# A change to a kernel

A Trainium2 kernel in raw Bass. Each change is traced through the code before it is run; then its result is given, and at the end why.

## The inputs

From the reference program:

~~~python
kernel_name = 'mk_decoder_preln_d1_seqx_r8_f0fbf6'
~~~

The reference program's inputs, by name, type and shape:

~~~text
x: float32 [4, 512, 128]
ctx_1024: float32 [4, 77, 128]
L0_attn_W_query: float32 [128, 128]
L0_attn_W_key: float32 [128, 128]
L0_attn_W_value: float32 [128, 128]
L0_xattn_fm_w: float32 [8, 8]
L0_xattn_fm_b: float32 [8]
L0_xattn_fc_w: float32 [128, 256]
L0_xattn_fc_b: float32 [128]
L0_ffn_Wqkv: float32 [6, 128, 3072]
L0_ffn_q_scale: float32 [6, 64]
L0_ffn_k_scale: float32 [6, 64]
L0_ffn_Wo: float32 [6, 1024, 128]
L0_ffn_ln_g: float32 [6, 128]
L0_ffn_ln_b: float32 [6, 128]
L0_ffn_W1: float32 [6, 128, 682]
L0_ffn_b1: float32 [6, 682]
L0_ffn_W2: float32 [6, 341, 128]
L0_ffn_b2: float32 [6, 128]
~~~

## The kernel

This version passes the check below. Parts that the changes do not touch are left out, as marked.

~~~python
from contextlib import ExitStack
import numpy as np
import concourse.bass as bass
from concourse import mybir
ALU = mybir.AluOpType
ACT = mybir.ActivationFunctionType
AX = mybir.AxisListType
F32 = mybir.dt.float32
F32R = mybir.dt.float32r
I32 = mybir.dt.int32
P = 128
D = 128
BATCH, SEQ = 4, 512
GPB = SEQ // P
DEPTH = 6
NIT = DEPTH * BATCH
HEADS, DH = 16, 64
INNER = HEADS * DH
# ... lines 19 to 22 left out
CTX = 77
XH, XE, XF = 16, 8, 16
ATT_SCALE = 1.0 / float(np.sqrt(128.0))
NEG = -1e30
RSQRT_MAGIC = float(0x5F3759DF)
LN_EPS = 1e-5
# ... lines 29 to 31 left out
def rotary_tables():
# ... lines 33 to 37 left out
    base = ((half + f(0.4 * DH)) / f(1.4 * DH)).astype(f)
    power = ((t - SEQ // 2) / f(WIN // 2)).astype(f)
    scale = np.power(base[None, :].astype(np.float64), power[:, None].astype(np.float64))
    cos, sin = np.cos(ang), np.sin(ang)
    kinds = []
    for s in (8.0 * scale, 1.0 / scale):
        kinds.append(np.concatenate([cos * s, cos * s], 1))
        kinds.append(np.concatenate([sin * s, -sin * s], 1))
    tab = np.stack(kinds, 1).astype(f)
    return np.ascontiguousarray(tab.reshape(GPB, P, 4, DH).transpose(1, 2, 0, 3))
def window_masks():
    m = np.zeros((2, P, 2, 64), np.float32)
    q = np.arange(WIN)[:, None]
    c = np.arange(WIN)[None, :]
    blk = np.concatenate([np.where(c >= q, 0.0, NEG), np.where(c <= q, 0.0, NEG)], 1)
    for first in range(2):
        for hp in range(2):
            for wpar in range(2):
                rows = slice(hp * 64 + wpar * 32, hp * 64 + wpar * 32 + 32)
                for half in range(2):
                    b = blk.copy()
                    if first and half == 0 and wpar == 0:
                        b[:, :WIN] = NEG
                    m[first, rows, half, :] = b
    return np.ascontiguousarray(m.reshape(2, P, P).transpose(1, 0, 2))
# ... lines 63 to 70 stand in the diff
    if isinstance(value, int) and value <= 0:
        return
    eng.wait_ge(semaphore, value)
def rsqrt_guess(v, y, w):
    return v.tensor_scalar(y.bitcast(I32), w.bitcast(I32), -0.5, RSQRT_MAGIC, ALU.mult, ALU.add)
def rsqrt_step(v, n, y, w, t):
    if n == 0:
        return v.scalar_tensor_tensor(out=t, in0=y, scalar=-0.5, in1=y, op0=ALU.mult, op1=ALU.mult)
    if n == 1:
        return v.tensor_tensor(t, t, w, ALU.mult)
    return v.scalar_tensor_tensor(out=y, in0=t, scalar=1.5, in1=y, op0=ALU.add, op1=ALU.mult)
def bcast(ap, axis, n):
    u = ap.unsqueeze(axis)
    shape = list(u.shape)
    shape[axis] = n
    return u.broadcast_to(shape)
def rows(dram, n):
    return bass.AP(tensor=dram.tensor, offset=dram.offset, ap=[[0, n]] + [list(x) for x in dram.ap])
def decoder(nc, a, out):
    with ExitStack() as ctx:
        def sb(name, shape, dt=F32):
            return ctx.enter_context(nc.sbuf_tensor(name, shape, dt))
        k = dict(
            bank=[ctx.enter_context(nc.psum_tensor(f"bank{i}", [P, 512], F32)) for i in range(8)],
# ... lines 95 to 101 stand in the diff
            mask=sb("mask", [P, 2, P]),
            w_hi=nc.dram_tensor("proj_w_high", [DEPTH, P, 3 * INNER], F32, kind="Internal").ap(),
            w_lo=nc.dram_tensor("proj_w_low", [DEPTH, P, 3 * INNER], F32, kind="Internal").ap(),
            rot=sb("rot", [P, DEPTH, 4, GPB * DH]),
        )
        with ExitStack() as part:
# ... lines 108 to 134 stand in the diff
    raw = sb("raw", [P, 3, INNER])
# ... lines 136 to 149 stand in the diff
    mqk = sb("mqk", [P, P])
    wvT = sb("wvT", [P, P])
    cx = sb("cx", [CTX, BATCH, D])
    cxs = sb("cxs", [CTX, D])
# ... lines 154 to 161 stand in the diff
    va = sb("va", [P, GPB, D])
    eq = sb("eq", [P, 2, SEQ])
    pa = sb("pa", [P, 2, SEQ])
    paT = sb("paT", [P, 2, SEQ])
# ... lines 166 to 184 stand in the diff
    s_pv, s_att = sem("pv_made"), sem("att_added")
# ... lines 186 to 223 stand in the diff
                    sp.dma_start(raw[:, c, :], a["L0_ffn_Wqkv"][layer, :, INNER * c:INNER * (c + 1)]).then_inc(s_raw[c], 16)
                for c in range(3):
                    sp.wait_ge(s_low, 3 * layer + (c + 1))
# ... lines 227 to 281 stand in the diff
                for i in range(GPB):
                    pe.matmul(bank[3 + i][:, 0:P * (i + 1)], qp[:, P * i:P * i + P], xnT[:, 0:P * (i + 1)],
                              start=True, stop=True).then_inc(s_sc, 1)
                pe.wait_ge(s_va, cnt(b, 1, 1))
                for i in range(GPB):
                    pe.wait_ge(s_pa, cnt(b, GPB, i + 1))
                    if i >= 2:
                        pe.wait_ge(s_paT, cnt(b, GPB, i - 1))
                    tb = bank[7] if i % 2 == 0 else bank[1]
                    for c in range(i + 1):
                        last = pe.transpose(tb[:, P * c:P * c + P], pa[:, i % 2, P * c:P * c + P], ident[:, :])
                    last.then_inc(s_paT_p, 1)
                    pe.wait_ge(s_paT, cnt(b, GPB, i + 1))
                    if i >= 2:
                        pe.wait_ge(s_att, cnt(b, GPB, i - 1))
                    for c in range(i + 1):
# ... lines 298 to 384 stand in the diff
                    if i >= 2:
                        act.wait_ge(s_paT_p, cnt(b, GPB, i - 1))
                    act.activation(pa[:, i % 2, 0:w], bank[3 + i][:, 0:w], ACT.Exp, bias=amax[:, i:i + 1],
                                   scale=ATT_SCALE, accum_out=asum[:, i:i + 1]).then_inc(s_pa, 1)
                    act.wait_ge(s_paT_p, cnt(b, GPB, i + 1))
                    if i >= 2:
# ... lines 391 to 429 stand in the diff
            def link(ins, wait=True):
                links[0] += 1
# ... lines 432 to 452 stand in the diff
                    link(dve.reciprocal(ainv[:, i:i + 1], asum[:, i:i + 1]))
# ... lines 454 to 470 stand in the diff
                        link(dve.tensor_reduce(xmax[:, n % 2, :], sc, AX.X, ALU.max))
                        if n >= 2:
                            dve.wait_ge(s_xp, cnt(b, N, n - 1))
                        dve.tensor_tensor(xd[:, n % 2, :].rearrange("p (h s) -> p h s", h=4), sc,
# ... lines 475 to 504 stand in the diff
        return part.enter_context(nc.sbuf_tensor(name, shape, dt))
    def sem(name):
        return part.enter_context(nc.semaphore(name))
    xT = sb("xT", [P, 2, SEQ + 1], F32R)
    xs = sb("xs", [P, 2, D])
    xs_part = sb("xs_part", [P, 2, 2, D], F32R)
    w_hi = sb("w_hi", [P, 3 * INNER], F32R)
    w_lo = sb("w_lo", [P, 3 * INNER], F32R)
    wo = sb("wo", [P, PAIRS, D])
    w1 = sb("w1", [P, 2 * FF])
    w2 = sb("w2", [P, 3, D])
    lng = sb("lng", [P, 1])
    lnb = sb("lnb", [P, 1])
    b1c = sb("b1c", [P, 6])
# ... lines 519 to 542 left out
    st = sb("st", [P, GPB, 6])
    mv = sb("mv", [P, GPB, 2])
    lw = sb("lw", [P, 3, GPB])
# ... lines 546 to 555 left out
    s = {key: sem(name) for key, name in names.items()}
# ... lines 557 to 573 left out
    shifted = [sem(f"values_shifted_{j}") for j in range(GPB)]
# ... lines 575 to 581 left out
        for it in range(FIRST_LOOP):
# ... lines 583 to 585 left out
        for it in (NIT, NIT + 1):
            body(it)
    with nc.Block() as block:
        @block.sync
        def _(sp):
            def load(layer, part_no):
                cols = slice(INNER * part_no, INNER * (part_no + 1))
                for dst, src in ((w_hi, k["w_hi"]), (w_lo, k["w_lo"])):
                    sp.dma_start(dst[:, cols].bitcast(F32), src[layer, :, cols]).then_inc(s[("wq_in", "wk_in", "wv_in")[part_no]], 16)
            def load_wo(layer):
                sp.dma_start(wo[:, :, :], w_d["Wo"][layer, :, :].rearrange("(c p) d -> p c d", p=P)).then_inc(s["wo_in"], 16)
            def load_ffn(layer):
                sp.dma_start(w1[:, :], w_d["W1"][layer, :, :]).then_inc(s["wf_in"], 16)
                w2_d = w_d["W2"][layer, :, :]
                sp.dma_start(w2[:, 0:2, :], w2_d[0:2 * P, :].rearrange("(c p) d -> p c d", p=P)).then_inc(s["wf_in"], 16)
                lo, m = FCH[2]
                sp.dma_start(w2[0:m, 2, :], w2_d[lo:lo + m, :]).then_inc(s["wf_in"], 16)
                col = lambda v, n: v.rearrange("(p o) -> p o", o=1)
                sp.dma_start(lng[:, :], col(w_d["ln_g"][layer, :], 1)).then_inc(s["wf_in"], 16)
                sp.dma_start(lnb[:, :], col(w_d["ln_b"][layer, :], 1)).then_inc(s["wf_in"], 16)
                b1 = w_d["b1"][layer, :]
                for n in range(2):
                    sp.dma_start(b1c[:, 3 * n:3 * n + 2],
                                 b1[FF * n:FF * n + 2 * P].rearrange("(c p) -> p c", p=P)).then_inc(s["wf_in"], 16)
                    sp.dma_start(b1c[0:m, 3 * n + 2:3 * n + 3], col(b1[FF * n + lo:FF * n + lo + m], 1)).then_inc(s["wf_in"], 16)
                sp.dma_start(w2[m:m + 1, 2, :], w_d["b2"][layer:layer + 1, :]).then_inc(s["wf_in"], 16)
            with nc.allow_non_contiguous_dma(reason="bias columns"):
# ... lines 613 to 616 left out
                def shift_values(it, j):
                    q = Step(it, j)
                    sp.wait_ge(s["v_r"], q.count(2, 0, 2))
                    if j > 0:
                        sp.dma_start(v_back[0:WIN, j, :], v_own[P - WIN:P, j - 1, :]).then_inc(shifted[j], 16)
                    sp.dma_start(v_back[WIN:P, j, :], v_own[0:P - WIN, j, :]).then_inc(shifted[j], 16)
                def layer_rows(layer):
                    g = BATCH * GPB * layer
                    for row in range(BATCH):
                        for j in range(GPB):
                            if layer > 0 and row == 1 and j == 0:
                                sp.wait_ge(s["wo_p"], g)
                                load_wo(layer)
                            shift_values(BATCH * layer + row, j)
                            if layer > 0 and row == 2 and j == 0:
                                sp.wait_ge(s["fadd"], BATCH * layer)
                                load_ffn(layer)
                layer_rows(0)
                for layer in range(1, DEPTH):
                    for n in range(3):
                        sp.wait_ge(s["proj"], NPROJ * (BATCH * GPB * layer - 1) + 2 * n + 2)
                        load(layer, n)
                    layer_rows(layer)
            sp.wait_ge(s["sum_r"], 1)
            sp.dma_start(out.rearrange("b (j p) d -> p (b j) d", p=P), skip[:, :, :]).then_inc(s["stored"], 16)
            sp.wait_ge(s["stored"], 16)
        @block.tensor
        def _(pe):
# ... lines 645 to 714 left out
            def scores(q, half):
# ... lines 716 to 735 left out
                last.then_inc(s["sc"], 1)
# ... lines 737 to 858 left out
        def _(act):
            def copy_x(q):
# ... lines 861 to 864 left out
                act.copy(xs_part[:, q.par(2), 0, :], stream[:, q.slot(2), :]).then_inc(s["xs_r"], 1)
            def shift_x(q):
# ... lines 867 to 871 left out
                src = bank[7][:, 0:2 * P].rearrange("p (n t) -> p n t", n=2)
                act.copy(xT[0:64, :, lo:lo + P], src[0:64])
                act.copy(xT[64:P, :, lo + 1:lo + 1 + P], src[64:P]).then_inc(s["xt_r"], 1)
            def store_qkT(q, n):
# ... lines 876 to 878 left out
                src = bank[2 + half][:, :].rearrange("p (c t) -> p c t", c=4)
                if kind == 0:
                    dst = qT[:, 4 * half:4 * half + 4, :]
                else:
                    lo = WIN + P * q.idx(-2)
                    dst = kT[:, 4 * half:4 * half + 4, lo:lo + P]
                act.copy(dst, src).then_inc(s["qkT_r"], 1)
# ... lines 886 to 895 left out
            def exponentials(q, half):
                act.wait_ge(s["dif"], q.count(2, -2, half + 1))
                need(act, s["pT_p"], q.count(2, -4, half + 1))
                act.activation(prob[:, q.par(-2), 512 * half:512 * half + 512], sdif[:, half, :],
                               ACT.Exp).then_inc(s["ex"], 1)
            def store_att(q, half):
                act.wait_ge(s["av"], q.count(2, -3, half + 1))
                need(act, s["aT_p"], q.count(2, -4, half + 1))
                act.copy(att[:, 512 * half:512 * half + 512], bank[6 if half == 0 else 4][:, :]).then_inc(s["av_r"], 1)
# ... lines 905 to 908 left out
            def store_values(q, n):
# ... lines 910 to 912 left out
                act.copy(v_own[:, q.idx(0), 512 * n:512 * n + 512], bank[n % 2][:, :]).then_inc(s["v_r"], 1)
            def ffn_job(q, n):
# ... lines 915 to 919 left out
                if n == 0:
                    act.copy(f_xT[0:64, 0:SEQ], bank[7][0:64, :])
                    act.copy(f_xT[64:P, 1:SEQ + 1], bank[7][64:P, :]).then_inc(s["f1"], 1)
                elif n == 1:
                    act.copy(f_x[:, :, :].rearrange("p j d -> p (j d)"), bank[7][:, :]).then_inc(s["f2"], 1)
                elif n == 2:
                    act.activation(f_nT[:, :], bank[7][:, :], ACT.Identity, bias=lnb[:, 0:1],
                                   scale=lng[:, 0:1]).then_inc(s["f4"], 1)
                elif n in (3, 5, 7):
                    c = (n - 3) // 2
                    m = FCH[c][1]
                    act.activation(f_h[0:m, c, :], bank[7][0:m, :], ACT.Gelu,
                                   bias=b1c[0:m, 3 + c:4 + c]).then_inc(s["fg"], 1)
                elif n < 9:
# ... lines 934 to 937 left out
                    act.activation(f_v[0:m, c % 2, :], bank[7][0:m, :], ACT.Identity,
                                   bias=b1c[0:m, c:c + 1]).then_inc(s["fv"], 1)
# ... lines 940 to 942 left out
            def copy_row(it):
# ... lines 944 to 946 left out
                act.copy(f_x[:, :, :], stream[:, bass.ds(((it - 2) % BATCH) * GPB, GPB), :]).then_inc(s["fx"], 1)
# ... lines 948 to 995 left out
        def _(pool):
            def normalise(q, kind):
# ... lines 998 to 1000 left out
                pool.tensor_tensor(x, x, bcast(nrm[:, q.par(-1), HEADS * kind:HEADS * (kind + 1)], 2, DH),
                                   ALU.mult).then_inc(s["qkn"], 1)
            def low_x(q):
# ... lines 1004 to 1006 left out
                pool.tensor_tensor(xs_part[:, q.par(1), 1, :], xs[:, q.par(1), :],
                                   xs_part[:, q.par(1), 0, :].bitcast(F32), ALU.subtract).then_inc(s["xlo"], 1)
            def ffn_product(q, c):
# ... lines 1010 to 1013 left out
                pool.tensor_tensor(f_h[0:m, c, :], f_h[0:m, c, :], f_v[0:m, c % 2, :], ALU.mult).then_inc(s["fh"], 1)
            def normalise_prob(q, half):
                pool.wait_ge(s["ps"], q.count(2, -2, half + 1))
                x = prob[:, q.par(-2), 512 * half:512 * half + 512].rearrange("p (c s) -> p c s", s=64)
                pool.tensor_tensor(x, x, bcast(pinv[:, half, :], 2, 64), ALU.mult).then_inc(s["pn"], 1)
            def rotate(q, kind):
                pool.wait_ge(s["ab"], q.count(4, 0, 2 * kind + 2))
                x = qk_c[:, q.par(0), kind, :]
                pool.tensor_tensor(x, x, qk_s[:, kind, :], ALU.add).then_inc(s["rotd"], 1)
# ... lines 1023 to 1049 left out
        def _(dve):
            links = [0]
            def link(ins):
                links[0] += 1
                ins.then_inc(s["link"], 1)
                return links[0]
            def linked(n):
                dve.wait_ge(s["link"], n)
            norm_link = [0]
            def norm_step(q, n):
# ... lines 1060 to 1071 left out
                ins = rsqrt_step(dve, (n - 2) % 3, y, w, ntmp[:, :])
                if n == 10:
                    ins.then_inc(s["nr"], 1)
                else:
                    norm_link[0] = link(ins)
            def score_mask(q, half):
                dve.wait_ge(s["sc"], q.count(2, -2, half + 1))
                need(dve, s["ex"], q.count(2, -3, half + 1))
                ins = dve.tensor_tensor(sdif[:, half, :].rearrange("p (c s) -> p c s", s=P),
                                        bank[4 + half][:, :].rearrange("p (c s) -> p c s", s=P),
                                        bcast(mask[:, 1 if q.idx(-2) == 0 else 0, :], 1, 4), ALU.add)
                ins.then_inc(s["sub"], 1)
# ... lines 1084 to 1087 left out
            def score_sub(q, half, after):
                linked(after)
                x = sdif[:, half, :].rearrange("p (c s) -> p c s", s=64)
                dve.tensor_tensor(x, x, bcast(smax[:, half, :], 2, 64), ALU.subtract).then_inc(s["dif"], 1)
# ... lines 1092 to 1095 left out
            def prob_inv(q, half, after):
                linked(after)
                need(dve, s["pn"], q.count(2, -3, half + 1))
                dve.reciprocal(pinv[:, half, :], psm[:, half, :]).then_inc(s["ps"], 1)
# ... lines 1100 to 1111 left out
            def sin_part(q, n):
# ... lines 1113 to 1116 left out
                dst = qk_s[:, kind, 512 * half:512 * half + 512].rearrange("p (h r d) -> p h r d", r=2, d=DH // 2)
# ... lines 1118 to 1169 left out
            def body(it):
                links[0] = 0
                for j in range(GPB):
# ... lines 1173 to 1190 left out
                    norm = ffn_norm(q)
# ... lines 1192 to 1227 left out
                    dve.sem_inc(s["link"], -links[0])
# ... lines 1229 to 1254 left out
~~~

## The check

Each version is built for the chip and then run in the instruction-level simulator with its race detector on. The run must end, and the outputs must be finite and agree with the reference within bounds. A version can fail by a data race, a semaphore race, a deadlock, NaN or inf, wrong values, a read of memory that it has not written, or a refusal by the build. The simulator fills memory that was never written with NaN and refuses most reads of bytes that still belong to an earlier tile. The race detector takes semaphore waits and drains, with what follows from them, as order. Queue order serves between TensorE's matmuls and transposes, except in the row-tile case below; on another engine it does not order a compute instruction's write after an earlier compute instruction's read, whatever the distance. It also counts as data races, when nothing orders them, two engines on one PSUM bank and 32-partition quadrant, reads included; two matmuls from different row tiles of one tiling mode into one bank and quadrant; and two Pool instructions in which different Q7 cores both read or both write the same 16 partitions, the cores being counted from each operand's start partition. A wait on an engine's compute instruction covers its earlier compute instructions. Most reads of SBUF or PSUM bytes last written under another tensor's name are refused, padding included.

## Change 1, to the kernel above

~~~diff
--- before.py
+++ after.py
@@ -63,8 +63,10 @@
 def causal_mask():
     q = np.arange(P)[:, None]
     return np.where(np.arange(P)[None, :] <= q, 0.0, NEG).astype(np.float32)
-def head_mask():
-    return (np.arange(P)[:, None] // XE == np.arange(XH)[None, :]).astype(np.float32)
+def feature_heads():
+    return ((np.arange(P)[:, None] % (4 * XF)) // XF == np.arange(4)[None, :]).astype(np.float32)
+def feature_signs():
+    return np.where(np.arange(P)[:, None] % XF < XE, 1.0, -1.0).astype(np.float32)
 def cnt(it, per, c):
     return it * per + c
 def need(eng, semaphore, value):
@@ -95,7 +97,8 @@
             table_d=nc.inline_tensor(rotary_tables(), "rotary_const").ap(),
             mask_d=nc.inline_tensor(window_masks(), "mask_const").ap(),
             causal_d=nc.inline_tensor(causal_mask(), "causal_const").ap(),
-            hmask_d=nc.inline_tensor(head_mask(), "head_const").ap(),
+            head_d=nc.inline_tensor(feature_heads(), "head_const").ap(),
+            sign_d=nc.inline_tensor(feature_signs(), "sign_const").ap(),
             stream=sb("stream", [P, BATCH * GPB, D]),
             skip=sb("skip", [P, BATCH * GPB, D]),
             ident=sb("ident", [P, P]),
@@ -108,27 +111,16 @@
             front(nc, part, a, k)
         with ExitStack() as part:
             stack(nc, part, a, k, out)
-def layer_norm_tiles(dve, link, src, st, mv, w, y, t, dst, last):
-    for j in range(GPB):
-        link(dve.bn_stats(st[:, j, :], src(j)), j == GPB - 1)
-    for j in range(GPB):
-        link(dve.bn_aggr(mv[:, j, :], st[:, j, :]), j == GPB - 1)
-    link(dve.tensor_scalar(w, mv[:, :, 1], LN_EPS, None, ALU.add))
-    link(rsqrt_guess(dve, y, w))
-    for _ in range(3):
-        for n in range(3):
-            link(rsqrt_step(dve, n, y, w, t))
-    for j in range(GPB):
-        ins = dve.tensor_scalar(dst(j), src(j), mv[:, j, 0:1], y[:, j:j + 1], ALU.subtract, ALU.mult)
-    last(ins)
 def front(nc, part, a, k):
     bank, stream, skip, ident, mask, rot = (k[n] for n in ("bank", "stream", "skip", "ident", "mask", "rot"))
     def sb(name, shape, dt=F32):
         return part.enter_context(nc.sbuf_tensor("front_" + name, shape, dt))
     def sem(name):
         return part.enter_context(nc.semaphore("front_" + name))
+    T = BATCH * GPB
     NJ = XH // 4
     CW = 4 * CTX
+    VW = 32
     table = sb("table", [P, 4, GPB * DH])
     qscl = sb("qscl", [P, DEPTH, DH])
     kscl = sb("kscl", [P, DEPTH, DH])
@@ -136,14 +128,16 @@
     high = sb("high", [P, 3, INNER], F32R)
     low = sb("low", [P, 3, INNER], F32R)
     causal = sb("causal", [P, P])
-    hmask = sb("hmask", [P, XH])
+    head_of = sb("head_of", [P, 4])
+    sign = sb("sign", [P, 1])
     fmb = sb("fmb", [P, 1])
-    fmbn = sb("fmbn", [P, 1])
+    fmbs = sb("fmbs", [P, 1])
     fmrow = sb("fmrow", [CTX, P])
     fcb = sb("fcb", [P, D])
     bd = sb("bd", [P, P])
-    fcw = sb("fcw", [P, 2, P])
-    fcT = sb("fcT", [P, 2, P])
+    bdx = sb("bdx", [P, 2, P])
+    fcw = sb("fcw", [P, NJ, 4, VW])
+    fcT = sb("fcT", [P, NJ, P])
     wq = sb("wq", [P, P])
     wk = sb("wk", [P, P])
     wv = sb("wv", [P, P])
@@ -154,8 +148,8 @@
     cxT = sb("cxT", [P, CTX])
     ek = sb("ek", [P, 2, CTX])
     zrow = sb("zrow", [CTX, P])
-    vx = sb("vx", [CTX, XH, XF])
-    kx = sb("kx", [P, 2, XH, CTX])
+    vx = sb("vx", [CTX, XH, VW])
+    kx = sb("kx", [P, 2, 4, CTX])
     xn = sb("xn", [P, GPB, D])
     xnT = sb("xnT", [P, SEQ])
     qp = sb("qp", [P, SEQ])
@@ -166,19 +160,18 @@
     xd = sb("xd", [P, 2, CW])
     xp = sb("xp", [P, 2, CW])
     xpT = sb("xpT", [CTX, 2, 512])
-    xon = sb("xon", [P, XH, XF])
-    xoT = sb("xoT", [P, 2, P])
-    st = sb("st", [P, GPB, 6])
-    mv = sb("mv", [P, GPB, 2])
-    lw = sb("lw", [P, 3, GPB])
+    xoT = sb("xoT", [P, NJ, P])
+    st = sb("st", [P, T, 6])
+    mv = sb("mv", [P, T, 2])
+    lw = sb("lw", [P, 3, T])
     amax = sb("amax", [P, GPB])
     asum = sb("asum", [P, GPB])
     ainv = sb("ainv", [P, GPB])
     xmax = sb("xmax", [P, 2, 4])
-    xsum = sb("xsum", [P, 2, XH])
-    xinv = sb("xinv", [P, XH])
-    s_x, s_w, s_zero, s_bd, s_id = sem("x_in"), sem("weights_in"), sem("bd_zeroed"), sem("bd_in"), sem("ident_made")
-    s_const, s_nb, s_prep, s_prepped = sem("const_ready"), sem("fmbn_ready"), sem("prep_made"), sem("prep_out")
+    xsum = sb("xsum", [P, 2, 4])
+    xinv = sb("xinv", [P, 2, 4])
+    s_x, s_w, s_zero, s_bd, s_id = sem("x_in"), sem("weights_in"), sem("edges_zeroed"), sem("bd_in"), sem("ident_made")
+    s_const, s_prep, s_prepped = sem("const_ready"), sem("prep_made"), sem("prep_out")
     s_xn, s_xnT_p, s_xnT = sem("xn_ready"), sem("xnT_made"), sem("xnT_ready")
     s_qp_p, s_qp, s_va_p, s_va = sem("qp_made"), sem("qp_ready"), sem("va_made"), sem("va_ready")
     s_sc, s_nm, s_pa, s_paT_p, s_paT = sem("scores_made"), sem("max_ready"), sem("p_ready"), sem("pT_made"), sem("pT_ready")
@@ -186,38 +179,33 @@
     s_cxs, s_cxT_p, s_cxT, s_zk, s_ek, s_zr, s_vx, s_kx = (
         sem(n) for n in ("cxs_ready", "cxT_made", "cxT_ready", "zk_made", "ek_ready", "zrow_ready", "vx_ready", "kx_ready"))
     s_zq, s_eq = sem("zq_made"), sem("eq_ready")
-    s_xs, s_xd, s_xp, s_xm, s_xpT_p, s_xpT = (
-        sem(n) for n in ("xscores_made", "xdiff_ready", "xp_ready", "xsum_ready", "xpT_made", "xpT_ready"))
-    s_xav, s_xon, s_xoT_p, s_xoT, s_fc, s_xadd = (
-        sem(n) for n in ("xav_made", "xon_ready", "xoT_made", "xoT_ready", "fc_made", "xatt_added"))
-    s_link = sem("dve_link")
+    s_xs, s_xd, s_xp, s_xi, s_xpn, s_xpT_p, s_xpT = (
+        sem(n) for n in ("xscores_made", "xdiff_ready", "xp_ready", "xinv_ready", "xp_normed", "xpT_made", "xpT_ready"))
+    s_xav, s_xoT, s_fc, s_xadd = (sem(n) for n in ("xav_made", "xoT_ready", "fc_made", "xatt_added"))
+    s_skip, s_link = sem("skip_ready"), sem("dve_link")
     s_raw = [sem(f"raw_in_{c}") for c in range(3)]
     s_wst = [sem(f"parts_stored_{c}") for c in range(3)]
     s_high, s_low = sem("high_ready"), sem("low_ready")
-    consts = [
+    fm_b = a["L0_xattn_fm_b"]
+    small = [
+        (wq[:, :], a["L0_attn_W_query"]), (wk[:, :], a["L0_attn_W_key"]), (wv[:, :], a["L0_attn_W_value"]),
+        (causal[:, :], k["causal_d"]), (head_of[:, :], k["head_d"]), (sign[:, :], k["sign_d"]),
+        (cx[:, :, :], a["ctx_1024"].rearrange("b s d -> s b d")),
+        (fcb[:, :], rows(a["L0_xattn_fc_b"], P)),
+        (fmrow[:, :], bass.AP(tensor=fm_b.tensor, offset=0, ap=[[0, CTX], [0, XH], [1, XE]])),
+        (fmb[:, :], bass.AP(tensor=fm_b.tensor, offset=0, ap=[[0, XH], [1, XE], [1, 1]])),
         (table[:, :, :].rearrange("p k (j d) -> p k j d", d=DH), k["table_d"]),
-        (mask[:, :, :], k["mask_d"]), (causal[:, :], k["causal_d"]), (hmask[:, :], k["hmask_d"]),
+        (mask[:, :, :], k["mask_d"]),
         (qscl[:, :, :], rows(a["L0_ffn_q_scale"], P)), (kscl[:, :, :], rows(a["L0_ffn_k_scale"], P)),
-        (wq[:, :], a["L0_attn_W_query"]), (wk[:, :], a["L0_attn_W_key"]), (wv[:, :], a["L0_attn_W_value"]),
-        (cx[:, :, :], a["ctx_1024"].rearrange("b s d -> s b d")),
-        (fcw[:, :, :], a["L0_xattn_fc_w"].rearrange("o (c f) -> o c f", c=2)),
-        (fcb[:, :], rows(a["L0_xattn_fc_b"], P)),
-        (fmrow[:, :], bass.AP(tensor=a["L0_xattn_fm_b"].tensor, offset=0, ap=[[0, CTX], [0, XH], [1, XE]])),
-        (fmb[:, :], bass.AP(tensor=a["L0_xattn_fm_b"].tensor, offset=0, ap=[[0, XH], [1, XE], [1, 1]])),
     ]
+    ALL_SMALL = 16 * (len(small) + NJ)
     x_d = a["x"].rearrange("b (j p) d -> p (b j) d", p=P)
+    N = GPB * NJ
     with nc.Block() as block:
         @block.sync
         def _(sp):
             for b in range(BATCH):
                 sp.dma_start(stream[:, GPB * b:GPB * (b + 1), :], x_d[:, GPB * b:GPB * (b + 1), :]).then_inc(s_x, 16)
-            for dst, src in consts[:7]:
-                sp.dma_start(dst, src).then_inc(s_w, 16)
-            sp.wait_ge(s_zero, 1)
-            with nc.allow_non_contiguous_dma(reason="8 x 8 transposed blocks"):
-                for h in range(XH):
-                    r = slice(XE * h, XE * h + XE)
-                    sp.dma_start(bd[r, r], a["L0_xattn_fm_w"].rearrange("e d -> d e")).then_inc(s_bd, 16)
             def split(layer):
                 for c in range(3):
                     need(sp, s_low, 3 * layer + (c - 2))
@@ -227,55 +215,65 @@
                     sp.dma_start(k["w_hi"][layer, :, INNER * c:INNER * (c + 1)], high[:, c, :].bitcast(F32)).then_inc(s_wst[c], 16)
                     sp.dma_start(k["w_lo"][layer, :, INNER * c:INNER * (c + 1)], low[:, c, :].bitcast(F32)).then_inc(s_wst[c], 16)
             split(0)
+            sp.wait_ge(s_zero, 3)
+            with nc.allow_non_contiguous_dma(reason="8 x 8 transposed blocks"):
+                for h in range(XH):
+                    r = slice(XE * h, XE * h + XE)
+                    sp.dma_start(bd[r, r], a["L0_xattn_fm_w"].rearrange("e d -> d e")).then_inc(s_bd, 16)
             with sp.Fori(1, DEPTH) as layer:
                 split(layer)
             for c in range(3):
                 sp.wait_ge(s_wst[c], 32 * DEPTH)
         @block.gpsimd
         def _(pool):
-            pool.memset(bd[:, :], 0.0).then_inc(s_zero, 1)
             pool.memset(ident[:, :], 0.0).then_inc(s_id, 1)
             pool.wait_ge(s_id, 1)
             pool.affine_select(out=ident[:, :], in_=ident[:, :], compare_op=ALU.not_equal, fill=1.0, base=0,
                                pattern=[[-1, P]], channel_multiplier=1).then_inc(s_id, 1)
-            pool.wait_ge(s_w, 16 * len(consts))
+            pool.memset(fcw[:, :, :, :], 0.0).then_inc(s_zero, 1)
+            pool.memset(bd[:, :], 0.0).then_inc(s_zero, 1)
+            pool.memset(vx[:, :, :], 0.0).then_inc(s_zero, 1)
+            def split(layer):
+                for c in range(3):
+                    pool.wait_ge(s_high, 3 * layer + (c + 1))
+                    pool.tensor_tensor(low[:, c, :], raw[:, c, :], high[:, c, :].bitcast(F32),
+                                       ALU.subtract).then_inc(s_low, 1)
+            split(0)
+            with pool.Fori(1, DEPTH) as layer:
+                split(layer)
+            pool.wait_ge(s_w, ALL_SMALL)
             for layer in range(DEPTH):
                 for n, scl in enumerate((qscl, kscl)):
                     pool.tensor_tensor(
                         rot[:, layer, 2 * n:2 * n + 2, :].rearrange("p k (j d) -> p (k j) d", d=DH),
                         table[:, 2 * n:2 * n + 2, :].rearrange("p k (j d) -> p (k j) d", d=DH),
                         bcast(scl[:, layer, :], 1, 2 * GPB), ALU.mult).then_inc(s_const, 1)
-            def split(layer):
-                for c in range(3):
-                    pool.wait_ge(s_raw[c], 16 * (layer + 1))
-                    need(pool, s_wst[c], 32 * layer)
-                    pool.nop(nofuse=True)
-                    pool.tensor_copy(high[:, c, :], raw[:, c, :]).then_inc(s_high, 1)
-                    pool.wait_ge(s_high, 3 * layer + (c + 1))
-                    pool.tensor_tensor(low[:, c, :], raw[:, c, :], high[:, c, :].bitcast(F32),
-                                       ALU.subtract).then_inc(s_low, 1)
-            split(0)
-            with pool.Fori(1, DEPTH) as layer:
-                split(layer)
+            with pool.Fori(0, BATCH) as b:
+                for n in range(N):
+                    pool.wait_ge(s_xi, cnt(b, N, n + 1))
+                    x = xp[:, n % 2, :].rearrange("p (h s) -> p h s", h=4)
+                    pool.tensor_tensor(x, x, bcast(xinv[:, n % 2, :], 2, CTX), ALU.mult).then_inc(s_xpn, 1)
+            pool.wait_ge(s_xadd, T)
+            pool.tensor_copy(skip[:, :, :], stream[:, :, :]).then_inc(s_skip, 1)
         @block.tensor
         def _(pe):
             pe.wait_ge(s_id, 2)
-            pe.wait_ge(s_w, 16 * len(consts))
+            pe.wait_ge(s_w, ALL_SMALL)
             pe.matmul(bank[0][:, 0:P], wq[:, :], wk[:, :], start=True, stop=True)
             pe.transpose(bank[0][:, P:2 * P], wv[:, :], ident[:, :])
-            pe.transpose(bank[0][:, 2 * P:3 * P], fcw[:, 0, :], ident[:, :])
-            pe.transpose(bank[0][:, 3 * P:4 * P], fcw[:, 1, :], ident[:, :]).then_inc(s_prep, 1)
-            pe.wait_ge(s_bd, 16 * XH)
+            for c in range(NJ):
+                last = pe.transpose(bank[2][:, P * c:P * c + P], fcw[:, c, :, :].rearrange("p h f -> p (h f)"), ident[:, :])
+            last.then_inc(s_prep, 1)
             pe.wait_ge(s_prepped, 1)
             with pe.Fori(0, BATCH) as b:
-                pe.wait_ge(s_xn, cnt(b, 3, 1))
+                pe.wait_ge(s_xn, cnt(b, 1, 1))
                 for j in range(GPB):
-                    last = pe.transpose(bank[0][:, P * j:P * j + P], xn[:, j, :], ident[:, :])
+                    last = pe.transpose(bank[1][:, P * j:P * j + P], xn[:, j, :], ident[:, :])
                 last.then_inc(s_xnT_p, 1)
-                pe.wait_ge(s_xnT, cnt(b, 2, 1))
-                pe.matmul(bank[1][:, :], mqk[:, :], xnT[:, :], start=True, stop=True).then_inc(s_qp_p, 1)
+                pe.wait_ge(s_xnT, cnt(b, 1, 1))
+                pe.matmul(bank[7][:, :], mqk[:, :], xnT[:, :], start=True, stop=True).then_inc(s_qp_p, 1)
                 for j in range(GPB):
-                    last = pe.matmul(bank[2][:, P * j:P * j + P], xnT[:, P * j:P * j + P], wvT[:, :],
+                    last = pe.matmul(bank[0][:, P * j:P * j + P], xnT[:, P * j:P * j + P], wvT[:, :],
                                      start=True, stop=True)
                 last.then_inc(s_va_p, 1)
                 pe.wait_ge(s_qp, cnt(b, 1, 1))
@@ -298,87 +296,88 @@
                         last = pe.matmul(bank[2 * (i % 2)][:, 0:P], paT[:, i % 2, P * c:P * c + P], va[:, c, :],
                                          start=(c == 0), stop=(c == i))
                     last.then_inc(s_pv, 1)
-                pe.wait_ge(s_att, cnt(b, GPB, GPB))
+                pe.wait_ge(s_att, cnt(b, GPB, GPB - 1))
+            pe.wait_ge(s_att, T)
+            pe.wait_ge(s_bd, 16 * XH)
+            pe.wait_ge(s_const, 2 * DEPTH + 1)
+            with pe.Fori(0, BATCH) as b:
                 pe.wait_ge(s_cxs, cnt(b, 1, 1))
-                pe.transpose(bank[2][:, 0:CTX], cxs[:, :], ident[0:CTX, 0:CTX]).then_inc(s_cxT_p, 1)
+                pe.transpose(bank[3][:, 0:CTX], cxs[:, :], ident[0:CTX, 0:CTX]).then_inc(s_cxT_p, 1)
                 pe.wait_ge(s_cxT, cnt(b, 1, 1))
-                pe.matmul(bank[2][:, P:P + CTX], bd[:, :], cxT[:, :], start=True, stop=True)
-                pe.matmul(bank[2][0:CTX, 2 * P:3 * P], cxT[:, :], bd[:, :], start=True, stop=True).then_inc(s_zk, 1)
-                pe.wait_ge(s_xn, cnt(b, 3, 2))
+                for e in range(2):
+                    pe.matmul(bank[4][:, P * e:P * e + CTX], bdx[:, e, :], cxT[:, :], start=True, stop=True)
+                pe.matmul(bank[4][0:CTX, 2 * P:3 * P], cxT[:, :], bd[:, :], start=True, stop=True).then_inc(s_zk, 1)
+                pe.wait_ge(s_xn, cnt(b, 1, BATCH + 1))
                 for j in range(GPB):
                     last = pe.transpose(bank[0][:, P * j:P * j + P], xn[:, j, :], ident[:, :])
                 last.then_inc(s_xnT_p, 1)
-                pe.wait_ge(s_xnT, cnt(b, 2, 2))
-                pe.matmul(bank[1][:, :], bd[:, :], xnT[:, :], start=True, stop=True).then_inc(s_zq, 1)
-                pe.wait_ge(s_eq, cnt(b, 1, 1))
+                pe.wait_ge(s_xnT, cnt(b, 1, BATCH + 1))
+                for e in range(2):
+                    pe.matmul(bank[1 + e][:, :], bdx[:, e, :], xnT[:, :], start=True, stop=True).then_inc(s_zq, 1)
                 pe.wait_ge(s_kx, cnt(b, 1, 1))
                 pe.wait_ge(s_vx, cnt(b, 1, 1))
-                N = GPB * NJ
-                for n in range(N + 3):
+                for n in range(N + 4):
                     if n < N:
                         g, c = n // NJ, n % NJ
+                        pe.wait_ge(s_eq, cnt(b, 2, 1 + c // 2))
                         if n >= 2:
                             pe.wait_ge(s_xd, cnt(b, N, n - 1))
-                        sc = bank[3 + n % 2][:, 0:CW]
-                        for e in range(2):
-                            last = pe.matmul(sc, eq[:, e, P * g:P * g + P],
-                                             kx[:, e, 4 * c:4 * c + 4, :].rearrange("p h s -> p (h s)"),
-                                             start=(e == 0), stop=(e == 1))
-                        last.then_inc(s_xs, 1)
-                    if 1 <= n < N + 1:
-                        m = n - 1
-                        pe.wait_ge(s_xp, cnt(b, N, m + 1))
+                        r = slice(64 * (c % 2), 64 * (c % 2) + 64)
+                        pe.matmul(bank[3 + n % 2][:, 0:CW], eq[r, c // 2, P * g:P * g + P],
+                                  kx[r, c // 2, :, :].rearrange("p h s -> p (h s)"), start=True, stop=True).then_inc(s_xs, 1)
+                    if 2 <= n < N + 2:
+                        m = n - 2
+                        pe.wait_ge(s_xpn, cnt(b, N, m + 1))
                         if m >= 2:
                             pe.wait_ge(s_xpT, cnt(b, N, m - 1))
                         for h in range(4):
                             last = pe.transpose(bank[5 + m % 2][0:CTX, P * h:P * h + P],
                                                 xp[:, m % 2, CTX * h:CTX * h + CTX], ident[:, :])
                         last.then_inc(s_xpT_p, 1)
-                    if 2 <= n < N + 2:
-                        m = n - 2
+                    if 3 <= n < N + 3:
+                        m = n - 3
                         g, c = m // NJ, m % NJ
                         pe.wait_ge(s_xpT, cnt(b, N, m + 1))
                         if c == 0 and g > 0:
-                            pe.wait_ge(s_xon, cnt(b, GPB, g))
+                            pe.wait_ge(s_xoT, cnt(b, GPB, g))
                         for h in range(4):
-                            hh = 4 * c + h
-                            last = pe.matmul(bank[7][:, XF * hh:XF * hh + XF], xpT[:, m % 2, P * h:P * h + P],
-                                             vx[:, hh, :], start=True, stop=True)
+                            last = pe.matmul(bank[7][VW * h:VW * h + VW, P * c:P * c + P], vx[:, 4 * c + h, :],
+                                             xpT[:, m % 2, P * h:P * h + P], start=True, stop=True)
                         last.then_inc(s_xav, 1)
-                    if n >= 3 and (n - 3) % NJ == NJ - 1:
-                        g = (n - 3) // NJ
-                        pe.wait_ge(s_xon, cnt(b, GPB, g + 1))
-                        for c in range(2):
-                            last = pe.transpose(
-                                bank[1][:, P * c:P * c + P],
-                                xon[:, XH // 2 * c:XH // 2 * (c + 1), :].rearrange("p h f -> p (h f)"), ident[:, :])
-                        last.then_inc(s_xoT_p, 1)
+                    if n >= 4 and (n - 4) % NJ == NJ - 1:
+                        g = (n - 4) // NJ
                         pe.wait_ge(s_xoT, cnt(b, GPB, g + 1))
                         if g > 0:
                             pe.wait_ge(s_xadd, cnt(b, GPB, g))
-                        for c in range(2):
-                            last = pe.matmul(bank[2][:, 0:D], xoT[:, c, :], fcT[:, c, :], start=(c == 0), stop=(c == 1))
+                        for c in range(NJ):
+                            last = pe.matmul(bank[0][:, 0:D], xoT[:, c, :], fcT[:, c, :], start=(c == 0), stop=(c == NJ - 1))
                         last.then_inc(s_fc, 1)
                 pe.wait_ge(s_xadd, cnt(b, GPB, GPB))
         @block.scalar
         def _(act):
-            for dst, src in consts[7:]:
+            for dst, src in small:
                 act.dma_start(dst, src).then_inc(s_w, 16)
-            act.wait_ge(s_w, 16 * len(consts))
-            act.mul(fmbn[:, :], fmb[:, :], -1.0).then_inc(s_nb, 1)
+            act.wait_ge(s_zero, 1)
+            for c in range(NJ):
+                act.dma_start(fcw[:, c, :, 0:XF], a["L0_xattn_fc_w"][:, 4 * XF * c:4 * XF * (c + 1)].rearrange(
+                    "o (h f) -> o h f", f=XF)).then_inc(s_w, 16)
+            def round_weights(layer, c):
+                act.wait_ge(s_raw[c], 16 * (layer + 1))
+                need(act, s_wst[c], 32 * layer)
+                act.copy(high[:, c, :], raw[:, c, :]).then_inc(s_high, 1)
             act.wait_ge(s_prep, 1)
             act.copy(mqk[:, :], bank[0][:, 0:P])
             act.copy(wvT[:, :], bank[0][:, P:2 * P])
-            act.copy(fcT[:, :, :].rearrange("p c o -> p (c o)"), bank[0][:, 2 * P:4 * P]).then_inc(s_prepped, 1)
-            act.wait_ge(s_nb, 1)
+            act.copy(fcT[:, :, :].rearrange("p c o -> p (c o)"), bank[2][:, :]).then_inc(s_prepped, 1)
+            for c in range(3):
+                round_weights(0, c)
             with act.Fori(0, BATCH) as b:
-                act.wait_ge(s_xnT_p, cnt(b, 2, 1))
-                act.copy(xnT[:, :], bank[0][:, :]).then_inc(s_xnT, 1)
+                act.wait_ge(s_xnT_p, cnt(b, 1, 1))
+                act.copy(xnT[:, :], bank[1][:, :]).then_inc(s_xnT, 1)
                 act.wait_ge(s_qp_p, cnt(b, 1, 1))
-                act.copy(qp[:, :], bank[1][:, :]).then_inc(s_qp, 1)
+                act.copy(qp[:, :], bank[7][:, :]).then_inc(s_qp, 1)
                 act.wait_ge(s_va_p, cnt(b, 1, 1))
-                act.copy(va[:, :, :].rearrange("p j d -> p (j d)"), bank[2][:, :]).then_inc(s_va, 1)
-                act.copy(cxs[:, :], cx[:, b, :]).then_inc(s_cxs, 1)
+                act.copy(va[:, :, :].rearrange("p j d -> p (j d)"), bank[0][:, :]).then_inc(s_va, 1)
                 for i in range(GPB):
                     w = P * (i + 1)
                     act.wait_ge(s_nm, cnt(b, GPB, i + 1))
@@ -391,39 +390,53 @@
                         act.wait_ge(s_pv, cnt(b, GPB, i - 1))
                     tb = bank[7] if i % 2 == 0 else bank[1]
                     act.copy(paT[:, i % 2, 0:w], tb[:, 0:w]).then_inc(s_paT, 1)
+                for c in range(3):
+                    round_weights(b + 1, c)
+            for c in range(3):
+                round_weights(BATCH + 1, c)
+            act.wait_ge(s_w, ALL_SMALL)
+            act.wait_ge(s_bd, 16 * XH)
+            act.mul(fmbs[:, :], fmb[:, :], sign[:, 0:1]).then_inc(s_const, 1)
+            for e in range(2):
+                last = act.copy(bdx[:, e, :].rearrange("p (h r i) -> p h r i", r=2, i=XE),
+                                bcast(bd[:, P // 2 * e:P // 2 * (e + 1)].rearrange("p (h i) -> p h i", i=XE), 2, 2))
+            last.then_inc(s_const, 1)
+            act.wait_ge(s_const, 2 * DEPTH + 2)
+            with act.Fori(0, BATCH) as b:
+                act.copy(cxs[:, :], cx[:, b, :]).then_inc(s_cxs, 1)
                 act.wait_ge(s_cxT_p, cnt(b, 1, 1))
-                act.copy(cxT[:, :], bank[2][:, 0:CTX]).then_inc(s_cxT, 1)
+                act.copy(cxT[:, :], bank[3][:, 0:CTX]).then_inc(s_cxT, 1)
                 act.wait_ge(s_zk, cnt(b, 1, 1))
-                act.activation(ek[:, 0, :], bank[2][:, P:P + CTX], ACT.Exp, bias=fmb[:, 0:1])
-                act.activation(ek[:, 1, :], bank[2][:, P:P + CTX], ACT.Exp, bias=fmbn[:, 0:1],
-                               scale=-1.0).then_inc(s_ek, 1)
+                act.activation(ek[:, :, :], bank[4][:, 0:2 * P].rearrange("p (e t) -> p e t", e=2)[:, :, 0:CTX], ACT.Exp,
+                               bias=fmbs[:, 0:1], scale=sign[:, 0:1]).then_inc(s_ek, 1)
                 act.wait_ge(s_zr, cnt(b, 1, 1))
                 z3 = zrow[:, :].rearrange("p (h e) -> p h e", e=XE)
                 act.activation(vx[:, :, 0:XE], z3, ACT.Exp)
                 act.activation(vx[:, :, XE:XF], z3, ACT.Exp, scale=-1.0).then_inc(s_vx, 1)
-                act.wait_ge(s_xnT_p, cnt(b, 2, 2))
+                act.wait_ge(s_xnT_p, cnt(b, 1, BATCH + 1))
                 act.copy(xnT[:, :], bank[0][:, :]).then_inc(s_xnT, 1)
-                act.wait_ge(s_zq, cnt(b, 1, 1))
-                act.activation(eq[:, 0, :], bank[1][:, :], ACT.Exp, bias=fmb[:, 0:1])
-                act.activation(eq[:, 1, :], bank[1][:, :], ACT.Exp, bias=fmbn[:, 0:1], scale=-1.0).then_inc(s_eq, 1)
-                N = GPB * NJ
-                for n in range(N + 3):
+                for e in range(2):
+                    act.wait_ge(s_zq, cnt(b, 2, e + 1))
+                    act.activation(eq[:, e, :], bank[1 + e][:, :], ACT.Exp, bias=fmbs[:, 0:1],
+                                   scale=sign[:, 0:1]).then_inc(s_eq, 1)
+                for n in range(N + 4):
                     if n < N:
                         act.wait_ge(s_xd, cnt(b, N, n + 1))
                         if n >= 2:
                             act.wait_ge(s_xpT_p, cnt(b, N, n - 1))
-                            act.wait_ge(s_xm, cnt(b, N, n - 1))
                         act.activation(xp[:, n % 2, :], xd[:, n % 2, :], ACT.Exp, scale=ATT_SCALE).then_inc(s_xp, 1)
-                    if 1 <= n < N + 1:
-                        m = n - 1
+                    if 2 <= n < N + 2:
+                        m = n - 2
                         act.wait_ge(s_xpT_p, cnt(b, N, m + 1))
                         if m >= 2:
                             act.wait_ge(s_xav, cnt(b, N, m - 1))
                         act.copy(xpT[:, m % 2, :], bank[5 + m % 2][0:CTX, :]).then_inc(s_xpT, 1)
-                    if n >= 3 and (n - 3) % NJ == NJ - 1:
-                        g = (n - 3) // NJ
-                        act.wait_ge(s_xoT_p, cnt(b, GPB, g + 1))
-                        act.copy(xoT[:, :, :].rearrange("p c o -> p (c o)"), bank[1][:, 0:2 * P]).then_inc(s_xoT, 1)
+                    if n >= 4 and (n - 4) % NJ == NJ - 1:
+                        g = (n - 4) // NJ
+                        act.wait_ge(s_xav, cnt(b, N, NJ * (g + 1)))
+                        if g > 0:
+                            act.wait_ge(s_fc, cnt(b, GPB, g))
+                        act.copy(xoT[:, :, :].rearrange("p c t -> p (c t)"), bank[7][:, :]).then_inc(s_xoT, 1)
         @block.vector
         def _(dve):
             links = [0]
@@ -432,21 +445,43 @@
                 ins.then_inc(s_link, 1)
                 if wait:
                     dve.wait_ge(s_link, links[0])
+            def drop_links():
+                dve.wait_ge(s_link, links[0])
+                dve.sem_inc(s_link, -links[0])
+                links[0] = 0
+            w, y, t = lw[:, 0, :], lw[:, 1, :], lw[:, 2, :]
+            def statistics():
+                for j in range(T):
+                    link(dve.bn_stats(st[:, j, :], stream[:, j, :]), j == T - 1)
+                for j in range(T):
+                    link(dve.bn_aggr(mv[:, j, :], st[:, j, :]), j == T - 1)
+                link(dve.tensor_scalar(w, mv[:, :, 1], LN_EPS, None, ALU.add))
+                link(rsqrt_guess(dve, y, w))
+                for _ in range(3):
+                    for n in range(3):
+                        link(rsqrt_step(dve, n, y, w, t))
+                drop_links()
+            def normalise_row(b, before):
+                need(dve, s_xnT_p, before)
+                dve.nop(nofuse=True)
+                for j in range(GPB):
+                    i = b * GPB + j
+                    last = dve.tensor_scalar(xn[:, j, :], stream[:, i, :], mv[:, i, 0:1], lw[:, 1, bass.ds(i, 1)],
+                                             ALU.subtract, ALU.mult)
+                last.then_inc(s_xn, 1)
             dve.wait_ge(s_x, 16 * BATCH)
-            dve.wait_ge(s_w, 16 * len(consts))
+            dve.wait_ge(s_w, ALL_SMALL)
+            statistics()
             with dve.Fori(0, BATCH) as b:
-                links[0] = 0
                 def tile(j):
                     return stream[:, b * GPB + j, :]
-                def norm(dst, signal):
-                    layer_norm_tiles(dve, link, tile, st, mv, lw[:, 0, :], lw[:, 1, :], lw[:, 2, :], dst, signal)
-                norm(lambda j: xn[:, j, :], lambda ins: ins.then_inc(s_xn, 1))
+                normalise_row(b, 0)
                 for i in range(GPB):
                     dve.wait_ge(s_sc, cnt(b, GPB, i + 1))
-                    w = P * (i + 1)
-                    diag = bank[3 + i][:, P * i:w]
+                    wide = P * (i + 1)
+                    diag = bank[3 + i][:, P * i:wide]
                     link(dve.tensor_tensor(diag, diag, causal[:, :], ALU.add))
-                    link(dve.tensor_reduce(amax[:, i:i + 1], bank[3 + i][:, 0:w], AX.X, ALU.max))
+                    link(dve.tensor_reduce(amax[:, i:i + 1], bank[3 + i][:, 0:wide], AX.X, ALU.max))
                     dve.tensor_scalar(amax[:, i:i + 1], amax[:, i:i + 1], -ATT_SCALE, None, ALU.mult).then_inc(s_nm, 1)
                 for i in range(GPB):
                     dve.wait_ge(s_pa, cnt(b, GPB, i + 1))
@@ -454,17 +489,20 @@
                     dve.wait_ge(s_pv, cnt(b, GPB, i + 1))
                     dve.scalar_tensor_tensor(out=tile(i), in0=bank[2 * (i % 2)][:, 0:P], scalar=ainv[:, i:i + 1],
                                              in1=tile(i), op0=ALU.mult, op1=ALU.add).then_inc(s_att, 1)
-                dve.wait_ge(s_att, cnt(b, GPB, GPB))
-                dve.nop(nofuse=True)
-                norm(lambda j: xn[:, j, :], lambda ins: ins.then_inc(s_xn, 1))
+                drop_links()
+            dve.wait_ge(s_att, T)
+            statistics()
+            with dve.Fori(0, BATCH) as b:
+                def tile(j):
+                    return stream[:, b * GPB + j, :]
+                normalise_row(b, 0)
                 dve.wait_ge(s_ek, cnt(b, 1, 1))
                 for e in range(2):
-                    last = dve.tensor_tensor(kx[:, e, :, :], bcast(ek[:, e, :], 1, XH), bcast(hmask[:, :], 2, CTX),
+                    last = dve.tensor_tensor(kx[:, e, :, :], bcast(ek[:, e, :], 1, 4), bcast(head_of[:, :], 2, CTX),
                                              ALU.mult)
                 last.then_inc(s_kx, 1)
-                dve.tensor_tensor(zrow[:, :], bank[2][0:CTX, 2 * P:3 * P], fmrow[:, :], ALU.add).then_inc(s_zr, 1)
-                N = GPB * NJ
-                for n in range(N + 4):
+                dve.tensor_tensor(zrow[:, :], bank[4][0:CTX, 2 * P:3 * P], fmrow[:, :], ALU.add).then_inc(s_zr, 1)
+                for n in range(N + 5):
                     if n < N:
                         dve.wait_ge(s_xs, cnt(b, N, n + 1))
                         sc = bank[3 + n % 2][:, 0:CW].rearrange("p (h s) -> p h s", h=4)
@@ -475,30 +513,23 @@
                                           bcast(xmax[:, n % 2, :], 2, CTX), ALU.subtract).then_inc(s_xd, 1)
                     if 1 <= n < N + 1:
                         m = n - 1
-                        g, c = m // NJ, m % NJ
                         dve.wait_ge(s_xp, cnt(b, N, m + 1))
-                        dve.tensor_reduce(xsum[:, g % 2, 4 * c:4 * c + 4],
-                                          xp[:, m % 2, :].rearrange("p (h s) -> p h s", h=4),
-                                          AX.X, ALU.add).then_inc(s_xm, 1)
-                    if n >= 2 and (n - 2) % NJ == NJ - 1 and n - 2 < N:
-                        g = (n - 2) // NJ
-                        dve.wait_ge(s_xm, cnt(b, N, NJ * (g + 1)))
-                        link(dve.reciprocal(xinv[:, :], xsum[:, g % 2, :]))
-                        dve.wait_ge(s_xav, cnt(b, N, NJ * (g + 1)))
-                        if g > 0:
-                            dve.wait_ge(s_xoT_p, cnt(b, GPB, g))
-                        dve.tensor_tensor(xon[:, :, :], bank[7][:, 0:XH * XF].rearrange("p (h f) -> p h f", h=XH),
-                                          bcast(xinv[:, :], 2, XF), ALU.mult).then_inc(s_xon, 1)
-                    if n >= 4 and (n - 4) % NJ == NJ - 1:
-                        g = (n - 4) // NJ
+                        link(dve.tensor_reduce(xsum[:, m % 2, :], xp[:, m % 2, :].rearrange("p (h s) -> p h s", h=4),
+                                               AX.X, ALU.add))
+                        if m >= 2:
+                            dve.wait_ge(s_xpn, cnt(b, N, m - 1))
+                        dve.reciprocal(xinv[:, m % 2, :], xsum[:, m % 2, :]).then_inc(s_xi, 1)
+                    if n >= 5 and (n - 5) % NJ == NJ - 1:
+                        g = (n - 5) // NJ
                         dve.wait_ge(s_fc, cnt(b, GPB, g + 1))
-                        link(dve.tensor_tensor(tile(g), bank[2][:, 0:D], tile(g), ALU.add))
+                        link(dve.tensor_tensor(tile(g), bank[0][:, 0:D], tile(g), ALU.add))
                         dve.tensor_tensor(tile(g), tile(g), fcb[:, :], ALU.add).then_inc(s_xadd, 1)
-                dve.wait_ge(s_xadd, cnt(b, GPB, GPB))
-                link(dve.tensor_copy(skip[:, bass.ds(b * GPB, GPB), :], stream[:, bass.ds(b * GPB, GPB), :]))
-                norm(tile, lambda ins: ins.then_inc(s_xn, 1))
-                dve.wait_ge(s_xn, cnt(b, 3, 3))
-                dve.sem_inc(s_link, -links[0])
+                drop_links()
+            dve.wait_ge(s_xadd, T)
+            statistics()
+            dve.wait_ge(s_skip, 1)
+            for j in range(T):
+                dve.tensor_scalar(stream[:, j, :], stream[:, j, :], mv[:, j, 0:1], y[:, j:j + 1], ALU.subtract, ALU.mult)
 def stack(nc, part, a, k, out):
     bank, stream, skip, ident, mask, rot = (k[n] for n in ("bank", "stream", "skip", "ident", "mask", "rot"))
     def sb(name, shape, dt=F32):
~~~

### Trace

1. Hunks in order.
- Constants: `head_mask` gives way to `feature_heads` [128,4] and `feature_signs` [128,1], with `head_d` and `sign_d`.
- `layer_norm_tiles` is removed; `T = 16`, `VW = 32`, `N = 16`, `NJ = 4`.
- SBUF: new `head_of`, `sign`, `fmbs`, `bdx`; `fcw`, `fcT`, `vx`, `kx`, `xoT`, `st`, `mv`, `lw`, `xsum`, `xinv` reshaped; `xon` gone.
- Semaphores: new `s_xi`, `s_xpn`, `s_skip`; `ALL_SMALL = 16 * (14 + 4) = 288`.
- SP: the `bd` loads follow `split(0)` and wait for `s_zero` 3.
- Pool: memsets, `low` only, `rot`, normalisation of `xp`, the `skip` copy.
- PE: one row loop becomes two; banks reassigned; 64-row score matmuls; 32-column output matmuls.
- ACT: all small loads, `round_weights`, `fmbs`, `bdx`, two loops.
- DVE: `statistics`, `normalise_row`, `drop_links`, two loops, a final normalisation.

2. Space. `kx` falls from 2·16·77·4 = 9856 to 2464 bytes per partition; `fcw`, `fcT`, `bdx`, `vx`, `xoT` add about 1 KiB each. The net growth is small or negative.

3. `s_w` and `s_zero`. ACT issues 14 loads and 4 `fcw` loads: 288, equal to `ALL_SMALL`. The `fcw` loads wait for `s_zero` 1, the `fcw` memset. The `bd` loads wait for 3. The `vx` memset reaches ACT through `s_zero` 3, the `bd` DMAs and `act.wait_ge(s_bd, 16 * XH)`. Padding columns 16:32 of `fcw` and `vx` are written under their own names.

4. Weight rounding. ACT rounds layer 0, then layers 1 to 4 in the loop, then layer 5: 18 increments of `s_high`. Pool's layer 5 waits for 18. `high[:, c]` is rewritten after `s_wst[c] >= 32 * layer`, whose stores follow SP's wait on `s_low`, so Pool's read of `high` is covered. `round_weights(b + 1, c)` needs only SP and Pool progress, and Pool's `split` waits on ACT alone. No cycle forms.

5. First PE loop, banks. `bank[1]` transposes of row b+1 follow `pe.wait_ge(s_paT, cnt(b, GPB, 4))`, ACT's last read. `bank[0]` gets `va` of row b+1 after `pe.wait_ge(s_att, cnt(b, GPB, 3))`, which is DVE's read for i = 2. `bank[2]` (i = 1 of the next row) is written after `s_xn` of row b+1, a later DVE instruction than the i = 3 read. `bank[3..6]` follow `s_pa` up to 4. `xn` of row b+1: DVE waited `s_sc`, later on PE than the transposes. These hold.

6. `s_const`. Pool adds 12 (six layers, two each); ACT adds 1 for `fmbs` and 1 for the last `bdx` copy: 14 in all. PE has `pe.wait_ge(s_const, 2 * DEPTH + 1)`, which is 13. Which increments make 13? Twelve from Pool plus `fmbs`, or eleven from Pool plus both of ACT's. Pool's `rot` products follow `split(5)` and `s_w`; ACT's increments follow `round_weights(5, 2)`, `s_w` and `s_bd`. Nothing orders Pool's twelve against ACT's two. PE waited before on `s_att` 16 and `s_bd`; neither covers these increments. ACT's own wait for 14 is the full count and is unambiguous. For the data, `bdx` is still covered: PE waits on `s_cxs`, and that copy follows ACT's wait for 14. The wait for 13 nonetheless can be met by different sets of increments. A semaphore race is present, at the entry of PE's second loop.

7. Second loop, row 0 into row 1, `xn`. `normalise_row(b, 0)` makes `need` return at once. Row 0 writes `xn` after `s_att` 16; later rows after `s_fc`, which follows PE's transposes. Closed by `dve.wait_ge(s_fc, ...)`.

8. `cxs` and `bank[3]`. ACT rewrites `cxs` for row b+1 after waits on `s_xav`, later than PE's transpose. PE writes `bank[3]` for row b+1 after `s_xadd` cnt(b,4,4), later on DVE than its score reads. The score for n = 0 overwrites `bank[3]` after `s_cxT` was waited.

9. `bank[4]`. ACT reads it for `ek`; DVE reads it for `zrow` after `s_ek`; PE writes the n = 1 score after `s_kx` and `s_vx`, and `s_vx` follows `s_zr`. All three engines are sequenced.

10. Row tiles. Score n uses rows `64 * (c % 2)`, with c % 2 = n % 2, into `bank[3 + n % 2]`: n = 0 rows 0:64 into bank 3, n = 1 rows 64:128 into bank 4, n = 15 rows 64:128 into bank 4. Each bank sees one row tile of that mode. The output matmuls go to four separate quadrants of `bank[7]`, starting at 0, 32, 64, 96, which the Trainium skill, TensorE: Matmul & The Clock Gate, gives as legal column positions.

11. `xp` chain. ACT writes `xp[:, n % 2]` after `s_xpT_p` n−1, whose transposes waited on `s_xpn`, which follows `s_xi` and so DVE's sum. Cycle test at n = 2: ACT needs transpose m = 0, issued in PE's trip 2 after score 2 (needs `s_xd` 1) and `s_xpn` 1. DVE's trip 1 needs `s_xs` 2 and `s_xp` 1, both available. ACT's trip 2 copies `xpT` 0; PE's trip 3 needs `s_xd` 2, `s_xpn` 2, `s_xpT` 1. Progress continues. For `xinv` at m = 0 and 1 of row b+1, DVE's wait on `s_fc` follows PE's wait on `s_xpn` 16 of the row.

12. `bank[7]` and `xoT`. ACT's trip 7 copies g = 0 after `s_xav` 4, issued in PE's trip 6. PE's trip 7 waits `s_xoT` 1 before m = 4. ACT reaches that copy after exponential 7 (needs `s_xd` 8, from score 7, first in PE's trip 7, and transpose 5, also earlier in that trip). The last group falls on n = 19 for PE and ACT, n = 20 for DVE, inside the ranges. `bank[0]` for `fc` is guarded by `s_xadd`.

13. Values. `bdx[:, e]` column h·16 + r·8 + i holds head 8e + h; rows 64·(c % 2) of plane c // 2 hold heads 4c to 4c+3, and `head_of` selects (p % 64) // 16. `fmb[p]` is bias p % 8 and `sign` splits at 8. `fcT[:, c]` row 32h + f matches the `bank[7]` rows. The layout agrees.

14. Tail. Pool's copy to `skip` reads `stream` after `s_xadd` 16; DVE overwrites after `s_skip`. The block-end ordering against `stack` is left open here. `bass.ds(i, 1)` as a pointer scalar at a register offset: the Trainium skill does not say.

15. Weighing. The traced data accesses each close on a wait, and no cycle appeared. The fault found is step 6: the wait for 13 on `s_const`, fed by unordered Pool and ACT increments totalling 14, a property of the code on every schedule. A build refusal over the register-offset scalar is possible but unsupported by the printed lines. The forecast is a semaphore race.

Verdict before the run: it fails with a semaphore race (chance of passing: 22 in 100).

### Result

The version failed with a semaphore race.

~~~text
SemaphoreRace: PE (I-343) waits for semaphore $105 front_const_ready >= 13, which can be met by Activation (I-768) (incremented it to 1), Activation (I-770) (incremented it to 2), Pool (I-172) (incremented it to 3), Pool (I-173) (incremented it to 4), Pool (I-174) (incremented it to 5), Pool (I-175) (incremented it to 6), Pool (I-176) (incremented it to 7), Pool (I-177) (incremented it to 8), Pool (I-178) (incremented it to 9), Pool (I-179) (incremented it to 10), Pool (I-180) (incremented it to 11), Pool (I-181) (incremented it to 12), Pool (I-182) (incremented it to 13) and also by Activation (I-768) (incremented it to 1), Pool (I-172) (incremented it to 3), Pool (I-173) (incremented it to 4), Pool (I-174) (incremented it to 5), Pool (I-175) (incremented it to 6), Pool (I-176) (incremented it to 7), Pool (I-177) (incremented it to 8), Pool (I-178) (incremented it to 9), Pool (I-179) (i
~~~

## Trying a fix

Step 6 found it: PE (I-343) waits for 13 of the 14 `s_const` increments. The message's first set has Activation I-768 and I-770 plus eleven Pool increments; its second, cut off, starts without I-770. The repair tried here makes PE wait for the full 14.

~~~diff
--- before.py
+++ after.py
@@ -300,5 +300,5 @@
             pe.wait_ge(s_att, T)
             pe.wait_ge(s_bd, 16 * XH)
-            pe.wait_ge(s_const, 2 * DEPTH + 1)
+            pe.wait_ge(s_const, 2 * DEPTH + 2)
             with pe.Fori(0, BATCH) as b:
                 pe.wait_ge(s_cxs, cnt(b, 1, 1))
~~~

Only all twelve Pool and both ACT increments reach 14, so one set meets the wait, and it includes the last `bdx` copy. ACT already waits for 14 before its second loop, and none of the increments needs PE's second loop, so no cycle arises. No memory or count changes. The remaining risk is a second fault that the message hid, in the rebuilt loops or at the block's end; the printed waits look closed. Chance of passing: 83 in 100.

The patched version passed the check.

The pass confirms that the wait for 13 was the only fault the check found, and settles nothing about the chip. The patch cures the ambiguity: 14 needs all twelve Pool and both ACT increments. It adds no net order before PE's transpose, since `s_cxs` already followed ACT's wait for 14. The forecast's "No memory or count changes" is loose: the waited count rises from 13 to 14, while the increments stay as they were.

## Why change 1 failed

The deciding rule: a wait for at least a count is a semaphore race when an increment that it did not count can stand in for one that it counted, and is ordered neither after the wait nor after the increments that it counted. Here the fourteenth increment may be Pool's last or ACT's last, and neither is ordered after the other engine's increments or after PE's wait. Before the change Pool alone fed `s_const` in the printed lines, and ACT's bias signal had its own semaphore, `s_nb`.

By the code, only the checker objects. At 13 `bdx` may be unfinished, but PE's next wait is on `s_cxs`, whose copy follows `act.wait_ge(s_const, 2 * DEPTH + 2)`. A chip run of this version: not run.

The trace in hindsight. Step 6 decided it and holds; the message bears out its set with both of ACT's increments, and the other set is cut off.

Step 14 left the ordering against `stack` open. The patched version keeps that tail and the `bass.ds(i, 1)` pointer scalar, so the build accepts the scalar and the checker finds no race there; on a chip this is not run.

To carry over. When a change adds increments from a second engine to an existing semaphore, total the increments per engine and test every wait below the full total: it is safe only if the increments that it does not count cannot stand in for those that it counts, or are ordered after the wait or after those that it counts.
